# Two transformer layers: grouped attention, ternary linear, rotary linear attention, gated feed-forward

A Trainium2 kernel in raw Bass, and a series of changes to it. Each change is traced through the code, then its result is given.

The kernel keeps all eight batches of `x` in SBUF and adds each layer's result to them in place. Most matmul operands are split into a high part, copied by the scalar engine, and a low part, subtracted by the vector engine or GpSimd; `mm3` then sums up to three products in PSUM. In the linear-attention stage `linear(n)` is a software pipeline over batches, and the gated stage handles two batches per `gated(m)` in six hidden tiles. GpSimd does rotations, inverse deviations and residual adds, and the sync engine loads the inputs and stores each finished batch. Every engine has its own program, and counting semaphores that only rise order them against each other.

## The inputs

The reference program's inputs, by name, type and shape:

~~~text
L0_attn_x: float32 [8, 256, 256]
L0_attn_weight_qkv: float32 [3072, 256]
L0_attn_weight_proj: float32 [256, 2048]
L0_ffn_weight: float32 [256, 256]
L0_ffn_bias: float32 [256]
L0_ffn_ln_gamma: float32 [256]
L0_ffn_ln_beta: float32 [256]
L1_attn_W_in: float32 [768, 256]
L1_attn_b_in: float32 [768]
L1_attn_W_out: float32 [256, 256]
L1_attn_b_out: float32 [256]
L1_ffn_wq_gate: int32 [704, 256]
L1_ffn_s_gate: float32 [704]
L1_ffn_wq_up: int32 [704, 256]
L1_ffn_s_up: float32 [704]
L1_ffn_wq_down: int32 [256, 704]
L1_ffn_s_down: float32 [256]
~~~

## The kernel

This version passes the check below. Parts that the changes do not touch are left out, as marked.

~~~python
from contextlib import ExitStack
import numpy as np
import concourse.bass as bass
from concourse import mybir
F32 = mybir.dt.float32
F32R = mybir.dt.float32r
I32 = mybir.dt.int32
ALU = mybir.AluOpType
ACT = mybir.ActivationFunctionType
AX = mybir.AxisListType
P = 128
NB = 8
S = 256
D = 256
KT = D // P
ST = S // P
NH = 16
NG = 4
DH = 128
J = NH // 2
HEADS_PER_GROUP = NH // NG
SCALE = float(1.0 / np.sqrt(np.float32(DH)))
EPS = 1e-5
MASKED = -3.0e38
HID = 704
ZERO_POINT = 128.0
HT = -(-HID // P)
HLAST = HID - (HT - 1) * P
CH = 1024
NRAW = 7
PASSES = ((0, 0), (0, 1), (1, 0))
def build(nc, x_in, wk_in, wv_in, wq_in, wp_in, wt_in, gb_in, bias_in, bin_in, win_in, wout_in, wgu_in, sgu_in,
          wd_in, rope_in, out):
    with ExitStack() as ctx:
        def sb(name, shape, dt=F32):
            return ctx.enter_context(nc.sbuf_tensor(name, shape, dt))
        def sem(name):
            return ctx.enter_context(nc.semaphore(name))
# ... lines 39 to 118 left out
        bank = [ctx.enter_context(nc.psum_tensor(f"bank{i}", [P, 512], F32)) for i in range(8)]
# ... lines 120 to 211 left out
        s_lyT = sem("linear_yT_in_psum")
        s_lyhi = sem("linear_yT_hi")
        s_lylo = sem("linear_yT_lo")
        s_lo = sem("linear_out_in_psum")
        s_la = sem("linear_added")
        s_gn = sem("gated_xn_ready")
        s_gT = sem("gated_xT_in_psum")
        s_ghi = sem("gated_xT_hi")
        s_glo = sem("gated_xT_lo")
        s_gg = sem("gate_in_psum")
        s_gu_ = sem("up_in_psum")
        s_gs = sem("gate_ready")
        s_gh = sem("hidden_ready")
        s_ghh = sem("hidden_hi")
        s_ghl = sem("hidden_lo")
        s_gd = sem("down_in_psum")
        s_gsc = sem("down_scaled")
        s_ga = sem("gated_added")
        s_gl = sem("gated_last_pair_added")
        s_carrier = sem("wait_carrier")
        s_out = sem("out_stored")
        x_v = x_in.rearrange("b (t p) d -> b p t d", p=P)
        out_v = out.rearrange("b (t p) d -> b p t d", p=P)
        EARLY = ["k", ("q", 0), "v", ("q", 1)]
        LATE = [("p", 0), ("q", 2), ("p", 1), ("q", 3), ("p", 2), ("p", 3)]
        CHUNKS = EARLY[:3] + LATE[:1] + EARLY[3:] + LATE[1:]
        def chunk_parts(c):
            if c == "k":
                return wk_in, [big[:, a * CH:(a + 1) * CH] for a in range(2)]
            if c == "v":
                return wv_in, [big[:, (2 + a) * CH:(3 + a) * CH] for a in range(2)]
            if c[0] == "q":
                at = 4 + 2 * c[1]
                return wq_in[c[1]], [big[:, (at + a) * CH:(at + 1 + a) * CH] for a in range(2)]
            return wp_in[c[1]], [wp[:, c[1], a].rearrange("p h n -> p (h n)") for a in range(2)]
        def piece(src, room, first, last, rows=P):
            return src[0:rows, first:last], [part[0:rows, first:last] for part in room], rows
        in_room = [big[:, a * 1536:(a + 1) * 1536] for a in range(2)]
        gu_room = [big[:, 3072 + a * 4 * HID:3072 + (a + 1) * 4 * HID] for a in range(2)]
        out_room = [w1[:, (2 + 2 * a) * D:(4 + 2 * a) * D] for a in range(2)]
        down_room = [down[:, a].rearrange("p i n -> p (i n)") for a in range(2)]
        LAYER_WEIGHTS = [
# ... lines 254 to 259 left out
        LANDED = {IN0: (0, 16), IN1: (0, 16), OUT: (1, 16), GU0: (2, 16), GU1: (2, 16), DOWN0: (3, 32), DOWN1: (3, 32)}
        INTS = (GU0, GU1, DOWN0, DOWN1)
        def wait_apart(eng, semaphore, value):
            eng.wait_ge(semaphore, value)
            if not isinstance(value, int):
                eng.sem_inc(s_carrier, 1)
        def ahead(n, j, steps):
            return (n, j + steps) if j + steps < J else (n + 1, j + steps - J)
        def ternary_bank(n):
            return bO if isinstance(n, int) and n == NB - 1 else bM
        def v_bank(n, t):
            return ((bQ, bM) if isinstance(n, int) and n == 0 else (bT0, bT1))[t][:, 0:D]
        def z_of(n):
            return z_parts[isinstance(n, int) and n == NB - 1]
        def f32(ap):
            return ap.bitcast(F32)
        block = ctx.enter_context(nc.Block())
        @block.sync
        def _(sp):
            sp.dma_start(x[:, 0:ST, :], x_v[0]).then_inc(s_x[0], 16)
            for n, c in enumerate(CHUNKS):
                if n >= NRAW:
                    old = CHUNKS[n - NRAW]
                    sp.wait_ge(*((s_wsplit, EARLY.index(old) + 1) if old in EARLY else (s_wpool, LATE.index(old) + 1)))
                sp.dma_start(raw[:, n % NRAW, :], chunk_parts(c)[0]).then_inc(s_raw[n], 16)
                if n == 3:
                    sp.dma_start(x[:, ST:2 * ST, :], x_v[1]).then_inc(s_x[1], 16)
            sp.dma_start(raw_t, wt_in).then_inc(s_rawt, 16)
            for b in range(2, NB):
                sp.dma_start(x[:, ST * b:ST * (b + 1), :], x_v[b]).then_inc(s_x[b], 16)
            for dst, src in ((biases, bias_in), (b_in, bin_in), (gamma_beta, gb_in), (s_gu, sgu_in), (rope, rope_in)):
                sp.dma_start(dst[:], src).then_inc(s_tab, 16)
            sp.wait_ge(s_wsplit, len(EARLY))
            sp.wait_ge(s_wpool, len(LATE))
            sp.dma_start(raw_in, win_in).then_inc(s_rawl[0], 16)
            sp.dma_start(raw_out, wout_in).then_inc(s_rawl[1], 16)
            sp.dma_start(raw_gu.bitcast(I32), wgu_in).then_inc(s_rawl[2], 16)
            wd = raw_d.bitcast(I32).rearrange("p (i n) -> p i n", i=HT)
            sp.dma_start(wd[:, 0:HT - 1, :], wd_in[0:(HT - 1) * P, :].rearrange("(i p) n -> p i n", p=P)).then_inc(s_rawl[3], 16)
            sp.dma_start(wd[0:HLAST, HT - 1, :], wd_in[(HT - 1) * P:HID, :]).then_inc(s_rawl[3], 16)
            for b in range(NB):
                sp.wait_ge(*((s_ga, b + 3) if b < NB - 2 else (s_gl, b - NB + 3)))
                sp.dma_start(out_v[b], x[:, ST * b:ST * (b + 1), :]).then_inc(s_out, 16)
            sp.wait_ge(s_out, 16 * NB)
        @block.gpsimd
        def _(pool):
            pool.memset(ident[:], 0.0).then_inc(s_const, 1)
            pool.memset(mask[:], 0.0).then_inc(s_const, 1)
            pool.memset(exponent[:, :], -0.5)
            pool.memset(ones[:, :], 1.0)
            pool.memset(lo_sums[:, :], 0.0)
            pool.wait_ge(s_const, 2)
            pool.affine_select(out=ident[:], in_=ident[:], compare_op=ALU.not_equal, fill=1.0, base=0,
                               pattern=[[-1, P]], channel_multiplier=1).then_inc(s_const, 1)
            pool.affine_select(out=mask[:, P:2 * P], in_=mask[:, P:2 * P], compare_op=ALU.is_ge, fill=MASKED,
                               base=0, pattern=[[-1, P]], channel_multiplier=1).then_inc(s_const, 1)
            def inv_std(call):
                wait_apart(pool, s_mo, call + 1)
                pool.tensor_scalar(variance[:, :], moments[:, :, 1], EPS, None, ALU.add).then_inc(s_var, 1)
                pool.wait_ge(s_var, call + 1)
                pool.tensor_tensor(rstd[:, :], variance[:, :], exponent[:, 0:ST], ALU.pow).then_inc(s_rs, 1)
            def inv_std_twice(n):
                wait_apart(pool, s_fvar, n + 1)
                pool.tensor_tensor(t_rstd[:, :], t_variance[:, :], exponent[:, 0:ST], ALU.pow).then_inc(s_frs, 1)
            def add_row(n, row):
                xs = x[:, bass.ds(ST * n, ST), :]
                return pool.tensor_tensor(xs, xs, biases[:, row:row + 1, :].to_broadcast([P, ST, D]), ALU.add)
            def ternary_bias(n):
                wait_apart(pool, s_fn, n + 1)
                add_row(n, 0).then_inc(s_fb, 1)
            def rotate(n, q, t):
# ... lines 331 to 340 left out
                wait_apart(pool, s_lc, u + 1)
                pool.tensor_tensor(qk, rot1[:, t], rot2[:, t], ALU.add).then_inc(s_lr, 1)
            def k_inverse(n):
                wait_apart(pool, s_lsq, n + 1)
# ... lines 345 to 347 left out
            def linear_bias(n):
                wait_apart(pool, s_lres1, n + 1)
                add_row(n, 1).then_inc(s_lres, 1)
# ... lines 351 to 355 left out
            def late_lo(i):
# ... lines 357 to 359 left out
                pool.wait_ge(s_wph, i + 1)
                pool.tensor_tensor(lo, raw[:, n % NRAW, :], f32(hi), ALU.subtract).then_inc(s_wpool, 1)
            def gated_weights_lo(n, count):
                src, (high, low), _ = LAYER_WEIGHTS[n]
# ... lines 364 to 398 left out
            def linear(n, q, last):
                rotate(n, q, 0)
                inv_std(NB + 2 + n)
                rotate(n, q, 1)
                if isinstance(n, int) and n == 1:
                    ternary_bias(NB - 1)
                k_inverse(n)
                if not last:
                    linear_bias(n + 2)
# ... lines 408 to 413 left out
            for q in range(2):
                linear(NB - 2 + q, q, True)
            def finish(b, q):
                xs = x[:, bass.ds(ST * b, ST), :]
                wait_apart(pool, s_gsc, b + 1)
                pool.tensor_tensor(xs, xs, scaled[q][:, :, :], ALU.add).then_inc(s_ga, 1)
            pool.sem_inc(s_ga, 2)
            def gated(m, first, last):
                if not last:
                    inv_std(2 * NB + 2 * m + 2)
                if not first:
                    for q in range(2):
                        finish(2 * m - 2 + q, q)
                if not last:
                    inv_std(2 * NB + 2 * m + 3)
            gated(0, True, False)
            with pool.Fori(1, NB // 2 - 1) as m:
                gated(m, False, False)
            gated(NB // 2 - 1, False, True)
        def mm3(pe, out, lhs, rhs, first, last, passes=PASSES):
            for i, (a, b) in enumerate(passes):
                m = pe.matmul(out, lhs(a), rhs(b), start=first and i == 0, stop=last and i == len(passes) - 1,
                              skip_group_check=True)
            return m
        @block.tensor
        def _(pe):
            def transposes(out, src):
                for k in range(KT):
                    for t in range(ST):
                        m = pe.transpose(out[:, k * S + t * P:k * S + (t + 1) * P], src[:, t, k * P:(k + 1) * P], ident[:])
                return m
            def x_transpose(n):
                pe.wait_ge(s_xn, n + 1)
                if not (isinstance(n, int) and n == 0):
                    pe.wait_ge(*((s_half, 1) if isinstance(n, int) and n == 1 else (s_fa, n - 1)))
# ... lines 449 to 572 left out
            def ternary_transpose(n):
                pe.wait_ge(s_fn, n + 1)
                transposes(ternary_bank(n), txn).then_inc(s_fT, 1)
# ... lines 576 to 595 left out
            def linear_qkv(n, q, t):
                pe.wait_ge(s_llo, n + 1)
                if isinstance(n, int) and n == 0:
                    pe.wait_ge(s_blo, 1)
                    pe.wait_ge(s_lwlo, 2)
                    pe.wait_ge(s_mx, 2 * J * NB)
                    pe.wait_ge(s_qlo, J * NB)
                else:
                    pe.wait_ge(s_le, ST * n - ST + t + 1)
                    pe.wait_ge(s_lv, ST * n - ST + t + 1)
                for out, a0, a1 in ((bQK[t][:, :], 0, 2 * D), (v_bank(n, t), 2 * D, 3 * D)):
                    for k in range(KT):
                        m = mm3(pe, out, lambda a: xTs[q][:, a, k, t * P:(t + 1) * P], lambda a: lin_w[:, a, k, a0:a1],
                                k == 0, k == KT - 1 and a0 == 0)
                for a in range(2):
                    m = pe.matmul(v_bank(n, t), mean_rows, v_bias[:, a, :], start=False, stop=a == 1, skip_group_check=True)
                m.then_inc(s_lp, 1)
            def linear_sum(n):
                pe.wait_ge(s_lkv, n + 1)
                if not (isinstance(n, int) and n == 0):
                    pe.wait_ge(s_lY, n)
                for t in range(ST):
                    m = pe.matmul(bQ[:, 0:D], ones[:, :], kv[:, t, :], start=t == 0, stop=t == ST - 1)
                m.then_inc(s_lA, 1)
            def linear_y_transpose(n):
                pe.wait_ge(s_lY, n + 1)
                if not (isinstance(n, int) and n == 0):
                    pe.wait_ge(s_lylo, n)
                transposes(bO, y).then_inc(s_lyT, 1)
            def linear_out(n):
                pe.wait_ge(s_lylo, n + 1)
                if isinstance(n, int) and n == 0:
                    pe.wait_ge(s_lwlo, 3)
                    pe.wait_ge(s_fa, NB)
                else:
                    pe.wait_ge(s_la, n)
                for t in range(ST):
                    for k in range(KT):
                        m = mm3(pe, bY[:, t * D:(t + 1) * D], lambda a: yT[:, a, k, t * P:(t + 1) * P],
                                lambda a: lin_out[:, a, k, :], k == 0, k == KT - 1)
                m.then_inc(s_lo, 1)
            def linear(n, q, qkv_on=True, sum_on=True, out_on=True, next_on=True, weight_parts=2):
                if qkv_on:
                    linear_qkv(n, q, 0)
                if isinstance(n, int) and n == 2:
                    ternary(NB - 1, bY)
                if out_on:
                    linear_y_transpose(n - 2)
                if next_on:
                    linear_transpose(n + 1)
                elif n <= NB:
                    gated_transpose(n - NB + 1)
                if qkv_on:
                    linear_qkv(n, q, 1)
                if isinstance(n, int) and n == NB:
                    gate_and_up(0, 0, weight_parts)
                if sum_on:
                    linear_sum(n - 1)
                if isinstance(n, int) and n == 1:
                    pe.wait_ge(s_olo, J * NB)
                    ternary_transpose(NB - 1)
                if isinstance(n, int) and n > NB:
                    gate_and_up(0, 1, weight_parts)
                if out_on:
                    linear_out(n - 2)
            bG, bU, bD = (bS0, bS1), (bT0, bT1), (bQ, bO)
            def gated_transpose(b):
                pe.wait_ge(s_gn, b + 1)
                if isinstance(b, int) and b == 0:
                    pe.wait_ge(s_flag, 1)
                else:
                    pe.wait_ge(s_glo, b)
                transposes(bM, xn).then_inc(s_gT, 1)
            def gate_and_up(m, i, weight_parts):
                u = HT * m + i
                rows = P if i < HT - 1 else HLAST
                if i == 0:
                    pe.wait_ge(s_glo, 2 * m + 2)
                if isinstance(m, int) and m == 0 and i == 0:
                    pe.wait_ge(s_gwlo, 1)
                    pe.wait_ge(s_le, ST * NB)
                    pe.wait_ge(s_lv, ST * NB)
                for g, (bank_of, done) in enumerate(((bG, s_gg), (bU, s_gu_))):
                    if not (isinstance(m, int) and m == 0 and i < 2):
                        wait_apart(pe, s_gh, u - 1)
                    for k in range(KT):
                        mm = mm3(pe, bank_of[i % 2][0:rows, :], lambda a: gate_up[:, a, g, k, i * P:i * P + rows],
                                 lambda a: xT4[:, m, a, k, :], k == 0, k == KT - 1, PASSES[:1 + weight_parts])
                    mm.then_inc(done, 1)
            def down_project(m, i, weight_parts):
                u = HT * m + i
                rows = P if i < HT - 1 else HLAST
                pe.wait_ge(s_ghl, u + 1)
                if i == 0:
                    if isinstance(m, int) and m == 0:
                        pe.wait_ge(s_dwlo, 1)
                        pe.wait_ge(s_lylo, NB)
                    else:
                        pe.wait_ge(s_gsc, 2 * m)
                for b in range(2):
                    for t in range(ST):
# ... lines 697 to 700 left out
                    if i == HT - 1:
                        mm.then_inc(s_gd, 1)
            def gated(m, first, last, weight_parts):
                for i in range(HT):
                    if not (first and i < 2):
                        gate_and_up(m, i, weight_parts)
                    if i > 1:
                        down_project(m, i - 2, weight_parts)
                    elif not first:
                        down_project(m - 1, HT - 2 + i, weight_parts)
                    if i in (2, 4) and not last:
                        gated_transpose(2 * m + 1 + i // 2)
            def keep_busy(count):
                for _ in range(count):
                    pe.transpose(bY[:, 0:P], ident[:], ident[:])
# ... lines 716 to 743 left out
            linear(NB - 1, 1, next_on=False)
            def rest(weight_parts):
                linear(NB, 0, qkv_on=False, next_on=False, weight_parts=weight_parts)
                linear(NB + 1, 1, qkv_on=False, sum_on=False, next_on=False, weight_parts=weight_parts)
# ... lines 748 to 760 left out
        def _(act):
            def hi(out, src, waits, done):
                act.wait_ge(*waits)
                act.activation(out, src, ACT.Copy).then_inc(done, 1)
            def early(i):
                n = CHUNKS.index(EARLY[i])
                act.wait_ge(s_raw[n], 16)
                act.activation(chunk_parts(EARLY[i])[1][0], raw[:, n % NRAW, :], ACT.Copy).then_inc(s_whi, 1)
            def late_hi(i):
                n = CHUNKS.index(LATE[i])
                act.wait_ge(s_raw[n], 16)
                act.activation(chunk_parts(LATE[i])[1][0], raw[:, n % NRAW, :], ACT.Copy).then_inc(s_wph, 1)
            def x_hi(n):
                hi(xT[:, 0].rearrange("p k s -> p (k s)"), bM[:, :], (s_xTp, n + 1), s_xhi)
            def k_hi(n, half):
                hi(kT[:, 0, 2 * half:2 * half + 2].rearrange("p g s -> p (g s)"), bM[:, :], (s_kp, 2 * n + half + 1), s_khi)
            def v_hi(n, t):
                hi(v[:, 0, t], bM[:, :], (s_vp, 2 * n + t + 1), s_vhi)
            def q_hi(n, j):
                hi(qT[:, 0].rearrange("p h s -> p (h s)"), bQ[:, :], (s_qp, J * n + j + 1), s_qhi)
            def pT_hi(n, j):
                t = J * n + j
                hi(pT0[:, 0], bT0[:, :], (s_pTp, 2 * t + 1), s_pThi)
                hi(pT1[:, 0], bT1[:, 0:2 * P], (s_pTp, 2 * t + 2), s_pThi)
            def o_hi(n, j):
                hi(oT[:, j % 2, 0], bO[:, :], (s_op, J * n + j + 1), s_ohi)
# ... lines 787 to 853 left out
            def sum_lo(n):
                src, (_, low), rows = LAYER_WEIGHTS[n]
                i = INTS.index(n)
                act.activation(src, f32(low), ACT.Abs, accum_out=lo_sums[0:rows, i:i + 1]).then_inc(s_los, 1)
# ... lines 858 to 870 left out
            def linear_x_hi(n, q):
                hi(xTs[q][:, 0].rearrange("p k s -> p (k s)"), bM[:, :], (s_lT, n + 1), s_lhi)
            def gated_x_hi(b, m=0, q=None):
                q = b if q is None else q
                act.wait_ge(s_gT, b + 1)
                act.activation(xT4[:, m, 0, :, q * S:(q + 1) * S], bM[:, :].rearrange("p (k s) -> p k s", k=KT),
                               ACT.Copy).then_inc(s_ghi, 1)
            def linear_residual(n):
                act.wait_ge(s_lrs, n + 1)
                for t in range(ST):
                    xs = x[:, bass.ds(ST * n + t, 1), :].rearrange("p o d -> p (o d)")
                    m = act.activation(xs, xs, ACT.Identity, bias=residual_scale[:, 1, t:t + 1],
                                       scale=residual_scale[:, 0, t:t + 1])
                m.then_inc(s_lres1, 1)
            def linear_squares(n, q):
                act.wait_ge(s_lr, ST * n + ST)
                for t in range(ST):
                    m = act.activation(k_square[:, t, :], qkv[:, q, t, D:2 * D], ACT.Square, accum_out=k_norm[:, t:t + 1])
                m.then_inc(s_lsq, 1)
            def linear_v(n, q, t):
                act.wait_ge(s_lp, ST * n + t + 1)
                if t == 0 and not (isinstance(n, int) and n < 2):
                    act.wait_ge(s_lkv, n - 1)
                act.activation(qkv[:, q, t, 2 * D:3 * D], v_bank(n, t), ACT.Copy).then_inc(s_lv, 1)
            def linear(n, q, qkv_on=True, out_on=True, next_on=True, norm_on=True):
                if qkv_on:
                    linear_v(n, q, 0)
                if isinstance(n, int) and n == NB:
                    gated_x_hi(1)
                if out_on:
                    hi(yT[:, 0].rearrange("p k s -> p (k s)"), bO[:, :], (s_lyT, n - 1), s_lyhi)
                if next_on:
                    linear_x_hi(n + 1, 1 - q)
                elif n < NB:
                    gated_x_hi(0)
                if qkv_on:
                    linear_v(n, q, 1)
                if isinstance(n, int) and n == 1:
                    act.wait_ge(s_gwlo, 1)
                    sum_lo(GU0)
                    sum_lo(GU1)
                    ternary_hi(NB - 1)
                if isinstance(n, int) and n == NB - 2:
                    act.wait_ge(s_dwlo, 1)
                    sum_lo(DOWN0)
                    sum_lo(DOWN1)
                if qkv_on:
                    linear_squares(n, q)
                if norm_on:
                    linear_residual(n + 2)
            bG = (bS0, bS1)
            def gated_tile(m, i):
# ... lines 923 to 929 left out
                act.activation(hT[i % 3][0:rows, 0], hidden[i % 2][0:rows, :], ACT.Copy).then_inc(s_ghh, 1)
            def gated(m, first, last):
                for i in range(HT):
                    if not (first and i == 0):
                        gated_tile(m, i)
                    if i in (2, 4) and not last:
                        gated_x_hi(2 * m + 1 + i // 2, m + 1, i // 2 - 1)
            early(0)
            x_hi(0)
# ... lines 939 to 975 left out
        def _(dve):
            def x_tile(b, t):
                return x[:, bass.ds(ST * b + t, 1), :].rearrange("p o d -> p (o d)")
            def ln_moments(call, b):
                for t in range(ST):
                    m = dve.bn_stats(stats[:, t, :], x_tile(b, t))
                m.then_inc(s_st, 1)
                wait_apart(dve, s_st, call + 1)
                for t in range(ST):
                    m = dve.bn_aggr(moments[:, t, :], stats[:, t, :])
                m.then_inc(s_mo, 1)
            def ln_apply(call, b):
# ... lines 988 to 992 left out
                return m
            def lo(out, src, hi, waits, done):
                dve.wait_ge(*waits)
                dve.tensor_tensor(out, src, f32(hi), ALU.subtract).then_inc(done, 1)
# ... lines 997 to 1001 left out
            def x_apply(n):
                if not (isinstance(n, int) and n == 0):
                    dve.wait_ge(s_xTp, n)
                ln_apply(n, n).then_inc(s_xn, 1)
            def x_lo(n):
                lo(xT[:, 1].rearrange("p k s -> p (k s)"), bM[:, :], xT[:, 0].rearrange("p k s -> p (k s)"),
                   (s_xhi, n + 1), s_xlo)
            def k_lo(n, half):
                part = [kT[:, a, 2 * half:2 * half + 2].rearrange("p g s -> p (g s)") for a in range(2)]
                lo(part[1], bM[:, :], part[0], (s_khi, 2 * n + half + 1), s_klo)
            def v_lo(n, t):
                lo(v[:, 1, t], bM[:, :], v[:, 0, t], (s_vhi, 2 * n + t + 1), s_vlo)
            def q_lo(n, j):
                part = [qT[:, a].rearrange("p h s -> p (h s)") for a in range(2)]
                lo(part[1], bQ[:, :], part[0], (s_qhi, J * n + j + 1), s_qlo)
            def pT_lo(n, j, part):
                pT, src = ((pT0, bT0[:, :]), (pT1, bT1[:, 0:2 * P]))[part]
                lo(pT[:, 1], src, pT[:, 0], (s_pThi, 2 * (J * n + j) + part + 1), s_pTlo)
            def o_lo(n, j):
                lo(oT[:, j % 2, 1], bO[:, :], oT[:, j % 2, 0], (s_ohi, J * n + j + 1), s_olo)
            def row_max(n, j):
# ... lines 1023 to 1025 left out
                diagonal = mask[:, P:2 * P].rearrange("p (o n) -> p o n", o=1).to_broadcast([P, 2, P])
                dve.tensor_tensor(prob[:, j % 2, :, 0:P], halves[:, :, 0], diagonal, ALU.add).then_inc(s_sc, 1)
                def sum_and_max(i, r, src, other):
                    a, b = ((0, P), (P, 3 * P))[r]
# ... lines 1030 to 1050 left out
            def add_y(n):
                dve.wait_ge(s_yp, n + 1)
                xs = x[:, bass.ds(ST * n, ST), :].rearrange("p t d -> p (t d)")
                dve.tensor_tensor(xs, bY[:, :], xs, ALU.add).then_inc(s_ya, 1)
            def batch(n, last):
                for j in range(J):
# ... lines 1057 to 1109 left out
                if not last:
                    v_lo(n + 1, 0)
                    add_y(n)
            def ternary_weights(part):
                if part == 0:
                    dve.wait_ge(s_absp, 1)
                    dve.tensor_scalar(scale_eps[:, :], bM[:, 0:1], 1.0 / (D * D), EPS, ALU.mult, ALU.add).then_inc(s_half, 1)
                    dve.wait_ge(s_half, 1)
                    dve.tensor_scalar(half_scale[:, 0:1], scale_eps[:, :], 0.5, None, ALU.mult)
# ... lines 1119 to 1129 left out
            def late_layer_lo(n):
                src, (high, low), _ = LAYER_WEIGHTS[n]
                lo(low, src, high, (s_lwhi, n + 1), s_lwlo)
            def ternary_moments(n):
# ... lines 1134 to 1141 left out
                dve.wait_ge(s_fmo, n + 1)
                dve.tensor_scalar(t_variance[:, :], t_moments[:, :, 1], 1.0 + EPS, EPS * EPS, ALU.mult, ALU.add).then_inc(s_fvar, 1)
            def ternary_apply(n):
                dve.wait_ge(s_frs, n + 1)
# ... lines 1146 to 1149 left out
            def ternary_lo(n):
                lo(zT[:, 1].rearrange("p k s -> p (k s)"), z_of(n), zT[:, 0].rearrange("p k s -> p (k s)"), (s_fhi, n + 1), s_flo)
            def add_bank(n, out_bank, out_ready, residual_ready, done):
                dve.wait_ge(out_ready, n + 1)
                dve.wait_ge(residual_ready, n + 1)
                xs = x[:, bass.ds(ST * n, ST), :].rearrange("p t d -> p (t d)")
                dve.tensor_tensor(xs, out_bank[:, :], xs, ALU.add).then_inc(done, 1)
            def linear_apply(n):
                if isinstance(n, int) and n == 0:
# ... lines 1159 to 1162 left out
                ln_apply(NB + n, n).then_inc(s_ln, 1)
                dve.tensor_scalar(residual_scale[:, 0, :], rstd[:, :], 1.0, None, ALU.add)
                dve.scalar_tensor_tensor(residual_scale[:, 1, :], moments[:, :, 0], -1.0, rstd[:, :], ALU.mult,
                                         ALU.mult).then_inc(s_lrs, 1)
            def linear_x_lo(n, q):
                lo(xTs[q][:, 1].rearrange("p k s -> p (k s)"), bM[:, :], xTs[q][:, 0].rearrange("p k s -> p (k s)"), (s_lhi, n + 1), s_llo)
            def linear_qkv(n, q, t):
                dve.wait_ge(s_lp, ST * n + t + 1)
                if t == 0 and not (isinstance(n, int) and n < 2):
                    dve.wait_ge(s_lY, n - 1)
                u = ST * n + t
                dve.tensor_tensor(qkv[:, q, t, 0:2 * D], bQK[t][:, :], b_in[:, 0:2 * D], ALU.add).then_inc(s_le, 1)
                dve.wait_ge(s_le, u + 1)
                if not (isinstance(n, int) and n == 0):
                    dve.wait_ge(s_lr, u - 1)
                qk = qkv[:, q, t, 0:2 * D].rearrange("p (c d) -> p c d", c=2)[:, :, 0:P]
                dve.tensor_tensor(rot1[:, t], qk, rope[:, 0, t], ALU.mult).then_inc(s_lc, 1)
            def linear_kv(n, q):
                dve.wait_ge(s_lki, n + 1)
                if not (isinstance(n, int) and n == 0):
                    dve.wait_ge(s_lA, n)
                for t in range(ST):
                    m = dve.scalar_tensor_tensor(kv[:, t, :], qkv[:, q, t, D:2 * D], k_inv[:, t:t + 1],
                                                 qkv[:, q, t, 2 * D:3 * D], ALU.mult, ALU.mult)
                m.then_inc(s_lkv, 1)
            def linear_y(n, q):
                dve.wait_ge(s_lA, n + 1)
                if isinstance(n, int) and n == 0:
                    dve.wait_ge(s_fT, NB)
                for t in range(ST):
                    m = dve.tensor_tensor(y[:, t, :], bQ[:, 0:D], qkv[:, q, t, 0:D], ALU.mult)
                m.then_inc(s_lY, 1)
            def linear(n, q, qkv_on=True, sum_on=True, out_on=True, next_on=True, norm_on=True):
                if qkv_on:
                    linear_qkv(n, q, 0)
                if isinstance(n, int) and n == NB:
                    gated_x_lo(1)
                if sum_on:
                    linear_kv(n - 1, 1 - q)
                if isinstance(n, int) and n == NB:
                    dve.wait_ge(s_gn, 2)
                    ln_moments(2 * NB + 2, 2)
                if out_on:
                    part = [yT[:, a].rearrange("p k s -> p (k s)") for a in range(2)]
                    lo(part[1], bO[:, :], part[0], (s_lyhi, n - 1), s_lylo)
                if norm_on:
                    ln_moments(NB + 2 + n, n + 2)
                elif n < NB:
                    ln_moments(NB + 2 + n, n + 2 - NB)
                if next_on:
                    linear_x_lo(n + 1, 1 - q)
                elif n < NB:
                    gated_x_lo(0)
                if qkv_on:
                    linear_qkv(n, q, 1)
                if isinstance(n, int) and n == 1:
                    ternary_apply(NB - 1)
                if sum_on and not (isinstance(n, int) and n == 1):
                    linear_y(n - 1, 1 - q)
                if norm_on:
                    linear_apply(n + 2)
                elif n < NB:
                    gated_apply(n + 2 - NB)
                if isinstance(n, int) and n == 1:
                    linear_y(0, 0)
                if isinstance(n, int) and n >= NB:
                    hidden_tile(0, n - NB)
                    if n > NB:
                        gated_apply(2)
                if isinstance(n, int) and n > NB:
                    hidden_lo(0, 0)
                if out_on:
                    add_bank(n - 2, bY, s_lo, s_lres, s_la)
            def gated_apply(b):
                if isinstance(b, int) and b == 0:
                    dve.wait_ge(s_lT, NB)
                else:
                    dve.wait_ge(s_gT, b)
                ln_apply(2 * NB + b, b).then_inc(s_gn, 1)
            def gated_x_lo(b, m=0, q=None):
                q = b if q is None else q
                dve.wait_ge(s_ghi, b + 1)
                dve.tensor_tensor(xT4[:, m, 1, :, q * S:(q + 1) * S], bM[:, :].rearrange("p (k s) -> p k s", k=KT),
                                  f32(xT4[:, m, 0, :, q * S:(q + 1) * S]), ALU.subtract).then_inc(s_glo, 1)
            def hidden_tile(m, i):
                u = HT * m + i
                rows = P if i < HT - 1 else HLAST
                dve.wait_ge(s_gu_, u + 1)
                dve.wait_ge(s_gs, u + 1)
                if not (isinstance(m, int) and m == 0 and i < 2):
                    dve.wait_ge(s_ghl, u - 1)
                dve.scalar_tensor_tensor(hidden[i % 2][0:rows, :], bU[i % 2][0:rows, :], s_gu[0:rows, 1, i:i + 1],
                                         gate[0:rows, :], ALU.mult, ALU.mult).then_inc(s_gh, 1)
            def hidden_lo(m, i):
                rows = P if i < HT - 1 else HLAST
                dve.wait_ge(s_ghh, HT * m + i + 1)
                dve.tensor_tensor(hT[i % 3][0:rows, 1], hidden[i % 2][0:rows, :], f32(hT[i % 3][0:rows, 0]),
                                  ALU.subtract).then_inc(s_ghl, 1)
            def scale_down(b, q):
                dve.wait_ge(s_gd, b + 1)
                dve.wait_ge(s_ga, b + 1)
                for t in range(ST):
                    m = dve.tensor_tensor(scaled[q][:, t, :], bD[q][:, t * D:(t + 1) * D], biases[:, 2, :], ALU.mult)
                m.then_inc(s_gsc, 1)
            def gated(m, first, last):
                for i in range(HT):
                    if not (first and i < 2):
                        hidden_tile(m, i)
                    if i == 1 and not first:
                        for q in range(2):
                            scale_down(2 * m - 2 + q, q)
                    if i == 3 and not last:
                        gated_x_lo(2 * m + 2, m + 1, 0)
                    if i > 0:
                        if not (first and i == 1):
                            hidden_lo(m, i - 1)
                    elif not first:
                        hidden_lo(m - 1, HT - 1)
                    if not last:
                        if i == 4:
                            gated_x_lo(2 * m + 3, m + 1, 1)
                        if i in (1, 3) and not (first and i == 1):
                            gated_apply(2 * m + 2 + i // 2)
                        if i == 2:
                            dve.wait_ge(s_gn, 2 * m + 3)
                        if i in (0, 2) and not (first and i == 0):
                            ln_moments(2 * NB + 2 * m + 2 + i // 2, 2 * m + 2 + i // 2)
            bQK, bU, bD = (bS0, bS1), (bT0, bT1), (bQ, bO)
            dve.wait_ge(s_const, 4)
            dve.wait_ge(s_x[0], 16)
            ln_moments(0, 0)
            x_apply(0)
            early(0)
            x_lo(0)
            early(1)
            k_lo(0, 0)
            q_lo(0, 0)
            early(2)
            k_lo(0, 1)
            row_max(0, 0)
            q_lo(0, 1)
# ... lines 1304 to 1316 left out
            dve.wait_ge(s_lrs, 2)
            ln_moments(NB + 2, 2)
            linear_qkv(0, 0, 1)
            linear_x_lo(1, 1)
            add_y(NB - 1)
            ternary_moments(NB - 1)
            linear_apply(2)
            linear(1, 1, out_on=False)
            ternary_lo(NB - 1)
            for n in (DOWN0, DOWN1):
                src, (high, low), _ = LAYER_WEIGHTS[n]
                dve.wait_ge(s_lwhi, n + 1)
                m = dve.scalar_tensor_tensor(low, src.bitcast(I32), -ZERO_POINT, f32(high), ALU.add, ALU.subtract)
            m.then_inc(s_dwlo, 1)
            add_bank(NB - 1, bY, s_fp, s_fb, s_fa)
            with dve.Fori(1, NB // 2 - 1) as m:
                for q in range(2):
                    linear(2 * m + q, q)
            linear(NB - 2, 0, norm_on=False)
            dve.wait_ge(s_lop, 1)
            dve.tensor_reduce(lo_sum[:, :], bM[:, 0:4], AX.X, ALU.add).then_inc(s_lor, 1)
            dve.wait_ge(s_lor, 1)
            dve.tensor_scalar(lo_flag[:, :], lo_sum[:, :], 0.0, None, ALU.is_gt).then_inc(s_flag, 1)
            linear(NB - 1, 1, norm_on=False, next_on=False)
            linear(NB, 0, qkv_on=False, next_on=False, norm_on=False)
            linear(NB + 1, 1, qkv_on=False, sum_on=False, next_on=False, norm_on=False)
            gated(0, True, False)
            with dve.Fori(1, NB // 2 - 1) as m:
                gated(m, False, False)
            gated(NB // 2 - 1, False, True)
            hidden_lo(NB // 2 - 1, HT - 1)
            for q in range(2):
                b = NB - 2 + q
                scale_down(b, q)
                dve.wait_ge(s_gsc, b + 1)
                xs = x[:, ST * b:ST * (b + 1), :]
                dve.tensor_tensor(xs, xs, scaled[q][:, :, :], ALU.add).then_inc(s_gl, 1)
def kernel(**inputs):
    import concourse.bacc as bacc
    from concourse.bass_utils import run_bass_kernel_spmd
    def tiles(w):
        return w.reshape(-1, P, w.shape[1]).transpose(1, 0, 2)
    def rows(*vectors):
        return np.ascontiguousarray(np.stack([np.broadcast_to(r, (P, r.shape[-1])) for r in vectors], 1))
    w = {k: np.asarray(a) for k, a in inputs.items()}
    qkv = w["L0_attn_weight_qkv"].reshape(NG, HEADS_PER_GROUP + 2, DH, D)
    proj = w["L0_attn_weight_proj"].T.reshape(4, 4, DH, D)
    last = {k: w[k].T for k in ("L1_ffn_wq_gate", "L1_ffn_wq_up", "L1_ffn_wq_down")}
    inv_freq = np.float32(1.0) / np.float32(10000.0) ** (np.arange(0, P, 2, dtype=np.float32) / np.float32(P))
    angle = np.repeat(np.arange(S, dtype=np.float32)[:, None] * inv_freq[None, :], 2, axis=1).reshape(ST, P, P)
    sign = np.where(np.arange(P) % 2 == 0, np.float32(-1.0), np.float32(1.0))
    rope = np.stack([np.cos(angle), np.sin(angle) * sign]).astype(np.float32)
    hid = np.zeros((2, HT * P), np.float32)
    hid[0, :HID], hid[1, :HID] = w["L1_ffn_s_gate"], w["L1_ffn_s_up"]
    arrays = {
        "x": w["L0_attn_x"],
        "wk": tiles(qkv[:, HEADS_PER_GROUP].reshape(NG * DH, D).T),
        "wv": tiles(qkv[:, HEADS_PER_GROUP + 1].reshape(NG * DH, D).T),
        "wq": np.stack([tiles(qkv[g, :HEADS_PER_GROUP].reshape(-1, D).T) for g in range(NG)]),
        "wp": proj.transpose(0, 2, 1, 3),
        "wt": tiles(w["L0_ffn_weight"].T),
        "gamma_beta": np.stack([w["L0_ffn_ln_gamma"].reshape(KT, P), w["L0_ffn_ln_beta"].reshape(KT, P)]).transpose(2, 0, 1),
        "biases": rows(w["L0_ffn_bias"], w["L1_attn_b_out"], w["L1_ffn_s_down"]),
        "b_in": rows(w["L1_attn_b_in"]),
        "w_in": tiles(w["L1_attn_W_in"].T),
        "w_out": tiles(w["L1_attn_W_out"].T),
        "w_gu": np.stack([tiles(last["L1_ffn_wq_gate"]), tiles(last["L1_ffn_wq_up"])], 1),
        "s_gu": hid.reshape(2, HT, P).transpose(2, 0, 1),
        "w_down": last["L1_ffn_wq_down"],
        "rope": np.repeat(rope.transpose(2, 0, 1, 3)[:, :, :, None], 2, axis=3),
    }
    flat = {"wk", "wv", "wt", "w_in", "w_out", "w_gu", "b_in"}
    nc = bacc.Bacc("TRN2", target_bir_lowering=False, num_devices=1)
    aps = []
    for name, a in arrays.items():
        if name in flat:
            a = a.reshape(P, -1)
        if name in ("wq", "wp"):
            a = a.reshape(4, P, -1)
        arrays[name] = a = np.ascontiguousarray(a)
        aps.append(nc.dram_tensor("in_" + name, a.shape, mybir.dt.from_np(a.dtype), kind="ExternalInput").ap())
    out = nc.dram_tensor("out", (NB, S, D), F32, kind="ExternalOutput").ap()
    build(nc, *aps, out)
    return run_bass_kernel_spmd(nc, [{"in_" + k: a for k, a in arrays.items()}], core_ids=[0]).results[0]["out"]
~~~

## The check

Each version is built for the chip and then run in the instruction-level simulator with its race detector on. The run must end, and the outputs must be finite and agree with the reference within bounds. A version can fail by a data race (a PSUM bank conflict among them), a semaphore race, a deadlock, NaN or inf, wrong values, a read of memory that it has not written, or a refusal by the build. The simulator fills memory that was never written with NaN and refuses most reads of bytes that still belong to an earlier tile.

## Change 1, to the kernel above

This one passes the check and is taken as given; a later change starts from it.

~~~diff
--- before.py
+++ after.py
@@ -298,7 +298,7 @@
             sp.dma_start(wd[:, 0:HT - 1, :], wd_in[0:(HT - 1) * P, :].rearrange("(i p) n -> p i n", p=P)).then_inc(s_rawl[3], 16)
             sp.dma_start(wd[0:HLAST, HT - 1, :], wd_in[(HT - 1) * P:HID, :]).then_inc(s_rawl[3], 16)
             for b in range(NB):
-                sp.wait_ge(*((s_ga, b + 3) if b < NB - 2 else (s_gl, b - NB + 3)))
+                sp.wait_ge(s_ga, b + 3)
                 sp.dma_start(out_v[b], x[:, ST * b:ST * (b + 1), :]).then_inc(s_out, 16)
             sp.wait_ge(s_out, 16 * NB)
         @block.gpsimd
@@ -430,6 +430,8 @@
             with pool.Fori(1, NB // 2 - 1) as m:
                 gated(m, False, False)
             gated(NB // 2 - 1, False, True)
+            for q in range(2):
+                finish(NB - 2 + q, q)
         def mm3(pe, out, lhs, rhs, first, last, passes=PASSES):
             for i, (a, b) in enumerate(passes):
                 m = pe.matmul(out, lhs(a), rhs(b), start=first and i == 0, stop=last and i == len(passes) - 1,
@@ -647,8 +649,6 @@
                     gated_transpose(n - NB + 1)
                 if qkv_on:
                     linear_qkv(n, q, 1)
-                if isinstance(n, int) and n == NB:
-                    gate_and_up(0, 0, weight_parts)
                 if sum_on:
                     linear_sum(n - 1)
                 if isinstance(n, int) and n == 1:
@@ -658,6 +658,8 @@
                     gate_and_up(0, 1, weight_parts)
                 if out_on:
                     linear_out(n - 2)
+                if isinstance(n, int) and n == NB:
+                    gate_and_up(0, 0, weight_parts)
             bG, bU, bD = (bS0, bS1), (bT0, bT1), (bQ, bO)
             def gated_transpose(b):
                 pe.wait_ge(s_gn, b + 1)
@@ -895,14 +897,12 @@
             def linear(n, q, qkv_on=True, out_on=True, next_on=True, norm_on=True):
                 if qkv_on:
                     linear_v(n, q, 0)
-                if isinstance(n, int) and n == NB:
-                    gated_x_hi(1)
                 if out_on:
                     hi(yT[:, 0].rearrange("p k s -> p (k s)"), bO[:, :], (s_lyT, n - 1), s_lyhi)
                 if next_on:
                     linear_x_hi(n + 1, 1 - q)
-                elif n < NB:
-                    gated_x_hi(0)
+                elif n <= NB:
+                    gated_x_hi(n - NB + 1)
                 if qkv_on:
                     linear_v(n, q, 1)
                 if isinstance(n, int) and n == 1:
@@ -1195,24 +1195,19 @@
             def linear(n, q, qkv_on=True, sum_on=True, out_on=True, next_on=True, norm_on=True):
                 if qkv_on:
                     linear_qkv(n, q, 0)
-                if isinstance(n, int) and n == NB:
-                    gated_x_lo(1)
-                if sum_on:
-                    linear_kv(n - 1, 1 - q)
-                if isinstance(n, int) and n == NB:
-                    dve.wait_ge(s_gn, 2)
-                    ln_moments(2 * NB + 2, 2)
-                if out_on:
-                    part = [yT[:, a].rearrange("p k s -> p (k s)") for a in range(2)]
-                    lo(part[1], bO[:, :], part[0], (s_lyhi, n - 1), s_lylo)
                 if norm_on:
                     ln_moments(NB + 2 + n, n + 2)
                 elif n < NB:
                     ln_moments(NB + 2 + n, n + 2 - NB)
+                if sum_on:
+                    linear_kv(n - 1, 1 - q)
+                if out_on:
+                    part = [yT[:, a].rearrange("p k s -> p (k s)") for a in range(2)]
+                    lo(part[1], bO[:, :], part[0], (s_lyhi, n - 1), s_lylo)
                 if next_on:
                     linear_x_lo(n + 1, 1 - q)
-                elif n < NB:
-                    gated_x_lo(0)
+                elif n <= NB:
+                    gated_x_lo(n - NB + 1)
                 if qkv_on:
                     linear_qkv(n, q, 1)
                 if isinstance(n, int) and n == 1:
@@ -1225,11 +1220,8 @@
                     gated_apply(n + 2 - NB)
                 if isinstance(n, int) and n == 1:
                     linear_y(0, 0)
-                if isinstance(n, int) and n >= NB:
-                    hidden_tile(0, n - NB)
-                    if n > NB:
-                        gated_apply(2)
                 if isinstance(n, int) and n > NB:
+                    hidden_tile(0, 1)
                     hidden_lo(0, 0)
                 if out_on:
                     add_bank(n - 2, bY, s_lo, s_lres, s_la)
@@ -1281,11 +1273,11 @@
                     if not last:
                         if i == 4:
                             gated_x_lo(2 * m + 3, m + 1, 1)
-                        if i in (1, 3) and not (first and i == 1):
+                        if i in (1, 3):
                             gated_apply(2 * m + 2 + i // 2)
                         if i == 2:
                             dve.wait_ge(s_gn, 2 * m + 3)
-                        if i in (0, 2) and not (first and i == 0):
+                        if i in (0, 2):
                             ln_moments(2 * NB + 2 * m + 2 + i // 2, 2 * m + 2 + i // 2)
             bQK, bU, bD = (bS0, bS1), (bT0, bT1), (bQ, bO)
             dve.wait_ge(s_const, 4)
@@ -1339,6 +1331,7 @@
             dve.tensor_scalar(lo_flag[:, :], lo_sum[:, :], 0.0, None, ALU.is_gt).then_inc(s_flag, 1)
             linear(NB - 1, 1, norm_on=False, next_on=False)
             linear(NB, 0, qkv_on=False, next_on=False, norm_on=False)
+            hidden_tile(0, 0)
             linear(NB + 1, 1, qkv_on=False, sum_on=False, next_on=False, norm_on=False)
             gated(0, True, False)
             with dve.Fori(1, NB // 2 - 1) as m:
@@ -1346,11 +1339,7 @@
             gated(NB // 2 - 1, False, True)
             hidden_lo(NB // 2 - 1, HT - 1)
             for q in range(2):
-                b = NB - 2 + q
-                scale_down(b, q)
-                dve.wait_ge(s_gsc, b + 1)
-                xs = x[:, ST * b:ST * (b + 1), :]
-                dve.tensor_tensor(xs, xs, scaled[q][:, :, :], ALU.add).then_inc(s_gl, 1)
+                scale_down(NB - 2 + q, q)
 def kernel(**inputs):
     import concourse.bacc as bacc
     from concourse.bass_utils import run_bass_kernel_spmd
~~~

## Change 2, on top of change 1

~~~diff
--- before.py
+++ after.py
@@ -298,7 +298,7 @@
             sp.dma_start(wd[:, 0:HT - 1, :], wd_in[0:(HT - 1) * P, :].rearrange("(i p) n -> p i n", p=P)).then_inc(s_rawl[3], 16)
             sp.dma_start(wd[0:HLAST, HT - 1, :], wd_in[(HT - 1) * P:HID, :]).then_inc(s_rawl[3], 16)
             for b in range(NB):
-                sp.wait_ge(s_ga, b + 3)
+                sp.wait_ge(*((s_ga, b + 3) if b < NB - 2 else (s_gl, b - NB + 3)))
                 sp.dma_start(out_v[b], x[:, ST * b:ST * (b + 1), :]).then_inc(s_out, 16)
             sp.wait_ge(s_out, 16 * NB)
         @block.gpsimd
@@ -430,8 +430,6 @@
             with pool.Fori(1, NB // 2 - 1) as m:
                 gated(m, False, False)
             gated(NB // 2 - 1, False, True)
-            for q in range(2):
-                finish(NB - 2 + q, q)
         def mm3(pe, out, lhs, rhs, first, last, passes=PASSES):
             for i, (a, b) in enumerate(passes):
                 m = pe.matmul(out, lhs(a), rhs(b), start=first and i == 0, stop=last and i == len(passes) - 1,
@@ -1195,15 +1193,15 @@
             def linear(n, q, qkv_on=True, sum_on=True, out_on=True, next_on=True, norm_on=True):
                 if qkv_on:
                     linear_qkv(n, q, 0)
-                if norm_on:
-                    ln_moments(NB + 2 + n, n + 2)
-                elif n < NB:
-                    ln_moments(NB + 2 + n, n + 2 - NB)
                 if sum_on:
                     linear_kv(n - 1, 1 - q)
                 if out_on:
                     part = [yT[:, a].rearrange("p k s -> p (k s)") for a in range(2)]
                     lo(part[1], bO[:, :], part[0], (s_lyhi, n - 1), s_lylo)
+                if norm_on:
+                    ln_moments(NB + 2 + n, n + 2)
+                elif n < NB:
+                    ln_moments(NB + 2 + n, n + 2 - NB)
                 if next_on:
                     linear_x_lo(n + 1, 1 - q)
                 elif n <= NB:
@@ -1339,7 +1337,11 @@
             gated(NB // 2 - 1, False, True)
             hidden_lo(NB // 2 - 1, HT - 1)
             for q in range(2):
-                scale_down(NB - 2 + q, q)
+                b = NB - 2 + q
+                scale_down(b, q)
+                dve.wait_ge(s_gsc, b + 1)
+                xs = x[:, ST * b:ST * (b + 1), :]
+                dve.tensor_tensor(xs, xs, scaled[q][:, :, :], ALU.add).then_inc(s_gl, 1)
 def kernel(**inputs):
     import concourse.bacc as bacc
     from concourse.bass_utils import run_bass_kernel_spmd
~~~

The change returns the last two batches' final add to the vector engine under `s_gl`, and moves `ln_moments` in the vector engine's `linear` behind `linear_kv` and the `yT` subtraction. Two things are to be checked: whether each of the last two batches of `x` is added once and stored only afterwards, and whether `inv_std` still gets each `s_mo` count without a cycle of waits.

GpSimd puts 2 on `s_ga` and runs `finish(2 * m - 2 + q, q)` for `m` from 1 to 3, batches 0 to 5, so `s_ga` ends at 8. The stores of those batches ask for `b + 3`, at most 8. For batches 6 and 7 the vector engine runs `scale_down(b, q)`, waits for `s_gsc` at `b + 1`, adds `scaled[q]` and raises `s_gl`. Those two stores ask for `s_gl` at 1 and 2. `scale_down(7, 1)` needs `s_ga` at 8, which `finish(5, 1)` supplies. Each batch gets one add, completed before its store.

GpSimd stands at `inv_std(NB + 2 + n)` after `rotate(n, q, 0)`. Before `ln_moments` the vector engine now waits for `s_lki` at `n`, from `k_inverse(n - 1)` in GpSimd's previous `linear`. It also waits for `s_lA` at `n - 1`, from `linear_sum(n - 2)`, and `s_lyhi` at `n - 1`, whose transpose needs `linear_y(n - 2)` from the previous vector `linear`. None of these needs `inv_std(NB + 2 + n)`, so each `s_mo` count arrives.

Verdict: it passes the check.

Result: the version passed the check.

## Change 3, to the kernel above

~~~diff
--- before.py
+++ after.py
@@ -298,7 +298,7 @@
             sp.dma_start(wd[:, 0:HT - 1, :], wd_in[0:(HT - 1) * P, :].rearrange("(i p) n -> p i n", p=P)).then_inc(s_rawl[3], 16)
             sp.dma_start(wd[0:HLAST, HT - 1, :], wd_in[(HT - 1) * P:HID, :]).then_inc(s_rawl[3], 16)
             for b in range(NB):
-                sp.wait_ge(*((s_ga, b + 3) if b < NB - 2 else (s_gl, b - NB + 3)))
+                sp.wait_ge(s_ga, b + 3)
                 sp.dma_start(out_v[b], x[:, ST * b:ST * (b + 1), :]).then_inc(s_out, 16)
             sp.wait_ge(s_out, 16 * NB)
         @block.gpsimd
@@ -430,6 +430,8 @@
             with pool.Fori(1, NB // 2 - 1) as m:
                 gated(m, False, False)
             gated(NB // 2 - 1, False, True)
+            for q in range(2):
+                finish(NB - 2 + q, q)
         def mm3(pe, out, lhs, rhs, first, last, passes=PASSES):
             for i, (a, b) in enumerate(passes):
                 m = pe.matmul(out, lhs(a), rhs(b), start=first and i == 0, stop=last and i == len(passes) - 1,
~~~

The change adds `finish` calls for the last two batches at the end of the GpSimd program and makes every output store wait on `s_ga`. Two things are to be checked: whether `scaled[q]` is added exactly once to each of the last two batches of `x`, and whether every write to those rows is ordered before the store that `s_ga` releases.

`scale_down(b, q)` fills `scaled[q]` and raises `s_gsc` to `b + 1`. The vector engine's closing loop, which the diff leaves alone, then waits for that count for batches 6 and 7, adds `scaled[q]` into `xs` in place and raises `s_gl`. The new `finish(NB - 2 + q, q)` waits for the same `s_gsc` count and makes the same in-place add on GpSimd, raising `s_ga`. Two engines therefore add the same product to each of these batches.

With the added calls `s_ga` reaches 2 + 8 = 10, which meets the stores' 9 and 10, but no add of the vector engine raises it. For batch 6, `s_gsc` at 7 releases both engines. It is raised before the vector engine's add begins, so it says nothing of that add, and it is the only wait in `finish`. GpSimd reads those rows of `x` while the vector engine's write is unordered against it: a data race. The store has the same gap, since the diff drops its `s_gl` wait, but it is met later because it must first wait for `finish(6, 0)`.

Verdict: it fails with a data race.

Result: the version failed with a data race.

~~~text
RaceCondition: Single-core race (core 0)
READ(x) without proper synchronization with prior op WRITE(x) which is DVE instruction #1545, but this READ is only synchronized with DVE instructions through #1544.
Prior Instruction I-6123 : DVE TensorTensor wait:S[down_scaled]>=7 out=[dt.float32@x_set+3072:[[4096, 128], [1, 512]]] in=[dt.float32@x_set+3072:[[4096, 128], [1, 512]], dt.float32@y_set:[[512, 128], [1, 512]]] op=AluOpType.add  update:S[gated_last_pair_added]++1
Current Instruction I-558 :  PL TensorTensor wait:S[down_scaled]>=7 out=[dt.float32@x_set+3072:[[4096, 128], [1, 512]]] in=[dt.float32@x_set+3072:[[4096, 128], [1, 512]], dt.float32@y_set:[[512, 128], [1, 512]]] op=AluOpType.add  update:S[gated_added]++1
~~~

## Change 4, on top of change 2

~~~diff
--- before.py
+++ after.py
@@ -1218,8 +1218,11 @@
                     gated_apply(n + 2 - NB)
                 if isinstance(n, int) and n == 1:
                     linear_y(0, 0)
+                if isinstance(n, int) and n >= NB:
+                    hidden_tile(0, n - NB)
+                    if n > NB:
+                        gated_apply(2)
                 if isinstance(n, int) and n > NB:
-                    hidden_tile(0, 1)
                     hidden_lo(0, 0)
                 if out_on:
                     add_bank(n - 2, bY, s_lo, s_lres, s_la)
~~~

The change places `hidden_tile(0, n - NB)` for `n >= NB`, and `gated_apply(2)` for `n > NB`, inside the vector engine's `linear`, replacing the `hidden_tile(0, 1)` call there. Two things are to be checked: whether `hidden_tile` and `gated_apply` run once per tile and batch, so `s_gh` and `s_gn` keep their counts, and whether `ln_moments(2 * NB + 2, 2)` is issued before `gated_apply(2)` needs its result.

In the version it starts from, the vector engine's main program calls `hidden_tile(0, 0)` between `linear(NB, ...)` and `linear(NB + 1, ...)`, and the diff keeps that line. The new block calls `hidden_tile(0, n - NB)`, which at `n == NB` is also tile 0. Tile 0 is computed twice, and `s_gh` gains 2 for it.

Both calls write `hidden[0]`. Between them stands only `add_bank(NB - 2, ...)`, waiting on `s_lo` and `s_lres`. The `s_lo` count comes from `linear_out(NB - 2)`, which the tensor engine runs before `gate_and_up(0, 0)`, hence before the first tile. The second call waits for `s_gu_` and `s_gs` at 1, as the first did, and its `s_ghl` wait is skipped for `m == 0 and i < 2`. No wait counts the first write, so the second write to `hidden[0]` races with it.

`gated_apply(2)` is a second fault: it sits in `linear(NB + 1)`, while `ln_moments(2 * NB + 2, 2)` is issued in `gated(0, True, False)`, and it is repeated there at `i == 1`. The doubled tile comes first in the queue.

Verdict: it fails with a data race.

Result: the version failed with a data race.

~~~text
RaceCondition: Single-core race (core 0)
WRITE(raw) without proper synchronization with prior op WRITE(raw) which is DVE instruction #1438, but this WRITE is only synchronized with DVE instructions through #1435.
Prior Instruction I-5832 : DVE TensorScalarPtr wait:S[gate_ready]>=1 out=[dt.float32@raw_set+512:[[7168, 128], [1, 512]]] in=[dt.float32@bank4_set:[[512, 128], [1, 512]], dt.float32@s_gu_set+6:[[12, 128], [1, 1]], dt.float32@prob_set:[[1536, 128], [1, 512]]] op0=AluOpType.mult reverse0=False op1=AluOpType.mult reverse1=False apply_transpose=False is_tensor_scalar_addr=False is_scalar_tensor_tensor=True is_tensor_tensor_scan=False negate_second_output=False  update:S[hidden_ready]++1
[cut]
~~~
